# Transformer decoder layer with attention, context mixing and routed expert feed-forward

A Trainium2 kernel in raw Bass, and a series of changes to it. Each change is traced through the code, then its result is given.

The kernel unrolls a slot loop from `FIRST_SLOT` to `LAST_SLOT` in which every engine works on 16 batches of 128 tokens, and `chain_steps` tells each engine which of eight chain steps of which batch falls in a slot. The PE accumulates in PSUM, the DVE and ACT take results out and normalise, the Pool adds biases, computes inverse roots and scatters token rows to the experts, and the sync queue moves weights and tiles. Most per-batch buffers have two halves picked by `b % 2`. All order between engines comes from counting semaphores, and waits on a count such as `b + 1` tie each consumer to its producer.

## The inputs

The reference program's inputs, by name, type and shape:

~~~text
x: float32 [16, 128, 128]
ctx_1024: float32 [16, 120, 128]
L0_attn_wq_c: float32 [128]
L0_attn_wq_b: float32 [128]
L0_attn_wk_c: float32 [128]
L0_attn_wk_b: float32 [128]
L0_attn_wv_c: float32 [128]
L0_attn_wv_b: float32 [128]
L0_attn_wo_c: float32 [128]
L0_attn_wo_b: float32 [128]
L0_xattn_w_sim: float32 [384]
L0_xattn_b_sim: float32 [1]
L0_xattn_W_qv: float32 [512, 128]
L0_xattn_b_qv: float32 [128]
L0_ffn_gate_w: float32 [8, 128]
L0_ffn_gate_b: float32 [8]
L0_ffn_w1: float32 [8, 128, 512]
L0_ffn_b1: float32 [8, 512]
L0_ffn_w3: float32 [8, 128, 512]
L0_ffn_b3: float32 [8, 512]
L0_ffn_w2: float32 [8, 256, 128]
L0_ffn_b2: float32 [8, 128]
L0_ffn_sw1: float32 [128, 512]
L0_ffn_sb1: float32 [512]
L0_ffn_sw3: float32 [128, 512]
L0_ffn_sb3: float32 [512]
L0_ffn_sw2: float32 [256, 128]
L0_ffn_sb2: float32 [128]
~~~

## The kernel

This version passes the check below. Parts that the changes do not touch are left out, as marked.

~~~python
from contextlib import ExitStack
import numpy as np
import concourse.bass as bass
from concourse import mybir
F32 = mybir.dt.float32
F32R = mybir.dt.float32r
BF16 = mybir.dt.bfloat16
I32 = mybir.dt.int32
ALU = mybir.AluOpType
ACT = mybir.ActivationFunctionType
AX = mybir.AxisListType
P = 128
B = 16
D = 128
NC = 120
NC1 = NC + 1
H, HD = 16, 8
E = 8
I2, I = 512, 256
G4 = 4
NG = B // G4
U = 4
HG = H // U
RQ = 3 * HD
RM = RQ + 2
SCALE = float(HD) ** -0.5
EPS = 1e-5
ALPHA, LIMIT = 1.702, 7.0
BIG = 1e30
SG = 2
NA = B - G4 * SG
NR = (2 * B * P + E * (P - 1)) // P
NE = (2 * (NG - 1) * G4 * P - E * (P - 1)) // P
NT = NR + NA
BROWS = ((E + 1) * I2 // P, (E + 1) * I2 // P, (E + 1) * D // P)
LEAD = 7
GROUP_STEPS = {-4: 0, -2: 1, 2: 2}
SPILL_SLOTS = (-1, 3)
FIRST_SLOT, LAST_SLOT = -G4 * U - 4, 72
EARLY = (7,)
MIDDLE = (5, 6)
PREP_SLOT = -11
X_SLOTS = {-7: 1, 1: 2, 9: 3}
BIAS_SLOTS = {7: 0, 11: 1, 15: 2}
SHARED_SLOT, SHARED_SLOTS, SHARED_DOWN = 25, 20, 9
PAD_LOAD = 11
LAST_ROUTING = {6: (0,), 7: (1,), 8: (2,), 9: (3,), 10: (4, 5), 11: (6,), 12: (7,), 13: (8,)}
LAST_COUNT, LAST_TILES = 11, 14
LAST_SCATTER = {3: (0, 1), 4: (2,), 5: (3,), 6: (4, 5), 7: (6,), 8: (7,)}
RING, XRING = 4, 8
XW = D + 2
CAP = B * P + P
DUMMY = E * CAP
TOKENS = B * P
SMALL = 10
LATE_COUNT, COUNT_STEP = 7, 13
ROUTE_STEPS = 10
UP_SLOTS = {**{15 + 4 * e: e for e in range(E - 2)}, 67: E - 2, 68: E - 1}
DOWN_SLOTS = {17 + 4 * k: (2 * k, 2 * k + 1) for k in range(E // 2)}
ROUTE_SLOT = 25
FFN_SLOT = 67
EARLY_TILES = ROUTE_SLOT + G4 * U * (NG - 2) + ROUTE_STEPS - 1
def decoder_layer(nc, x, ctx_1024, wq_c, wq_b, wk_c, wk_b, wv_c, wv_b, wo_c, wo_b, w_sim, b_sim, W_qv, b_qv,
                  gate_w, gate_b, w1, b1, w3, b3, w2, b2, sw1, sb1, sw3, sb3, sw2, sb2, out):
    circ_scr = nc.dram_tensor("circ_scr", (4, 2 * D), F32)
    bias_scr = nc.dram_tensor("bias_scr", (3, sum(BROWS), P), BF16)
    parts_scr = nc.dram_tensor("parts_scr", (NG, 2, H, 3, HD, G4 * P), F32)
    xs = nc.dram_tensor("xs", (DUMMY + P, XW), F32)
    ys = nc.dram_tensor("ys", (2 * TOKENS, D), F32)
    ctx = ExitStack()
    with ctx:
        def sb(name, shape, dt=F32):
            return ctx.enter_context(nc.sbuf_tensor(name, shape, dt))
        def ps(name, shape):
            return ctx.enter_context(nc.psum_tensor(name, shape, F32))
        def sem(name):
            return ctx.enter_context(nc.semaphore(name))
# ... lines 78 to 93 left out
        bo_row = sb("bo_row", [P, D])
        bqv_row = sb("bqv_row", [P, D])
        gateb_row = sb("gateb_row", [P, E])
        ctx_sb = sb("ctx_sb", [NC1, B, D])
        wqv = sb("wqv", [P, 4, D])
        wsim = sb("wsim", [P, 3])
        bsim = sb("bsim", [P, 1])
# ... lines 101 to 112 left out
        X = sb("X", [P, B, D])
        X2 = sb("X2", [P, B, XW])
        X2T = sb("X2T", [P, 2, P])
        XT = sb("XT", [P, 2, G4 * P])
# ... lines 117 to 123 left out
        PT = sb("PT", [P, 4, HG * P])
        negmax = sb("negmax", [P, 2, H])
        max_pad = sb("max_pad", [P, P], F32R)
        max_parts = max_pad[:, 0:2 * H].rearrange("p (k h) -> p k h", k=2)
        ident_r = sb("ident_r", [P, P], F32R)
        maxT = sb("maxT", [2 * H, 2, P])
        inv_den = sb("inv_den", [P, 2, P])
        attnT = sb("attnT", [P, 2, P])
        XB = sb("XB", [P, 2, D])
        R = sb("R", [P, 2, D])
        stats = sb("stats", [P, 2, 6])
        meanvar = sb("meanvar", [P, 2, 2])
        vareps = sb("vareps", [P, 2])
        rstd = sb("rstd", [P, 2])
        stats2 = sb("stats2", [P, 2, 6])
        meanvar2 = sb("meanvar2", [P, 2, 2])
        vareps2 = sb("vareps2", [P, 2])
        rstd2 = sb("rstd2", [P, 2])
        X1 = sb("X1", [P, 2, D])
        X1T = sb("X1T", [P, 2, P])
        X1B = sb("X1B", [P, 2, D])
        Aexp = sb("Aexp", [P, 2, NC])
        Asum = sb("Asum", [P, 2])
        Ainv = sb("Ainv", [P, 2])
        A = sb("A", [P, 2, NC1])
        AT = sb("AT", [NC1, 2, P])
        top = sb("top", [1, 2])
        batt = sb("batt", [P, 2, P])
        batt_sum = sb("batt_sum", [1, 2])
        batt_inv = sb("batt_inv", [P, 2])
        batt_col = sb("batt_col", [P, 2])
        hqT = sb("hqT", [P, 2, P])
        hq_x = sb("hq_x", [P, 2, P])
        hc = sb("hc", [P, 2])
        wx = sb("wx", [P, 2, D])
        logit = sb("logit", [P, B, E])
        rexp = sb("rexp", [P, G4, E])
        biased = sb("biased", [P, G4, E])
        cand = sb("cand", [P, G4, E])
# ... lines 163 to 185 left out
        XR = sim_add[:].rearrange("p b j -> p (b j)")[:, 0:XRING * XW].rearrange("p (r x) -> p r x", r=XRING)
        XH = sb("XH", [P, 2, 3 * P])
# ... lines 188 to 196 left out
        YO = sim_rhs[:].rearrange("p b j -> p (b j)")[:, 0:RING * D].rearrange("p (r x) -> p r x", r=RING)
        Z = X
        Y = [t[:].bitcast(F32).rearrange("p k j (c n) -> p (k j c) n", n=D) for t in (Qst, Kst)]
# ... lines 200 to 212 left out
        s_circ = sem("s_circ")
        s_small = sem("s_small")
        s_qkb = sem("s_qkb")
        s_ctx = sem("s_ctx")
# ... lines 217 to 234 left out
        c_pool = sem("c_pool")
        c_ident = sem("c_ident")
        c_flip = sem("c_flip")
        circ_ps, circ_sb = sem("circ_ps"), sem("circ_sb")
        c_zero = sem("c_zero")
        c_kdiag = sem("c_kdiag")
        c_v = sem("c_v")
        c_pad = sem("c_pad")
        c_identr = sem("c_identr")
        c_bias = sem("c_bias")
        xT_ps, xT_sb = sem("xT_ps"), sem("xT_sb")
        qk_ps, hi_sb, lo_sb = sem("qk_ps"), sem("hi_sb"), sem("lo_sb")
        v_ps, v_sb = sem("v_ps"), sem("v_sb")
        xb_sb = sem("xb_sb")
        s_ps, max_sb = sem("s_ps"), sem("max_sb")
        mx_parts = sem("mx_parts")
        mxT_ps, mxT_sb = sem("mxT_ps"), sem("mxT_sb")
        sT_ps, p_sb, pv_ps = sem("sT_ps"), sem("p_sb"), sem("pv_ps")
        inv_sb, attn_sb = sem("inv_sb"), sem("attn_sb")
        o_ps, mv_sb, ve_sb, rs_sb, x1_sb = (sem(n) for n in ("o_ps", "mv_sb", "ve_sb", "rs_sb", "x1_sb"))
        x1T_ps, x1T_sb, x1b_sb = sem("x1T_ps"), sem("x1T_sb"), sem("x1b_sb")
        sim_ps, nm_sb, ae_sb, ai_sb, a_sb = (sem(n) for n in ("sim_ps", "nm_sb", "ae_sb", "ai_sb", "a_sb"))
        aT_ps, top_sb, be_sb, bi_sb, aT_sb = (sem(n) for n in ("aT_ps", "top_sb", "be_sb", "bi_sb", "aT_sb"))
        hq_ps, hq_sb, hqx_sb = sem("hq_ps"), sem("hq_sb"), sem("hqx_sb")
        hc_ps, hc_sb, wx_sb = sem("hc_ps"), sem("hc_sb"), sem("wx_sb")
        x2_ps, mv2_sb, ve2_sb, rs2_sb, x2_sb = (sem(n) for n in ("x2_ps", "mv2_sb", "ve2_sb", "rs2_sb", "x2_sb"))
        x2T_ps, x2T_sb = sem("x2T_ps"), sem("x2T_sb")
        gwT_ps, gwT_sb = sem("gwT_ps"), sem("gwT_sb")
        cT_ps, cT_sb, sr_sb = (sem(n) for n in ("cT_ps", "cT_sb", "sr_sb"))
        bias_step = sem("bias_step")
        lg_ps, lg_sb, rt, rlog_sb, rexp_sb, picked, cnt_ps, cnt_sb, slots_sb, tab_sb, pad_sb, marked = (
            sem(n) for n in ("lg_ps", "lg_sb", "rt", "rlog_sb", "rexp_sb", "picked", "cnt_ps", "cnt_sb", "slots_sb", "tab_sb", "pad_sb", "marked"))
        t_ps, xh_sb, a_ps, b_ps, up1_sb, prod_sb = (sem(n) for n in ("t_ps", "xh_sb", "a_ps", "b_ps", "up1_sb", "prod_sb"))
        g_sb, lin_gate_sb, th_sb, h_sb, y_ps, y_sb = (sem(n) for n in ("g_sb", "lin_gate_sb", "th_sb", "h_sb", "y_ps", "y_sb"))
        f1_sb, f3_sb, fs_sb, fm_sb, fv_sb, fr_sb, fo_sb, fo2_sb = (
            sem(n) for n in ("f1_sb", "f3_sb", "fs_sb", "fm_sb", "fv_sb", "fr_sb", "fo_sb", "fo2_sb"))
        block = ctx.enter_context(nc.Block())
        def chain_steps(n):
            t, j = n // U, n % U
            found = [(t - 2, 4 + j)] + ([(t - 3, 8)] if j == 0 else [])
            if j:
                found.append((t - 1, j))
            return [(b, k) for b, k in found if 0 <= b < B]
        def group_step(n):
            for g in range(NG):
                if n - G4 * U * (g - 1) in GROUP_STEPS:
                    return g, GROUP_STEPS[n - G4 * U * (g - 1)]
            return None
        def count_step(g):
            return COUNT_STEP if g < NG - 2 else LATE_COUNT
        def scatter_slot(g):
            return G4 * U * g + ROUTE_SLOT + count_step(g) + 3
        def scatters(g, n):
            i = n - scatter_slot(g)
            if g == NG - 2 and i >= G4:
                return [k for k in (2 * i - G4, 2 * i - G4 + 1) if k < 2 * G4]
            return [i] if 0 <= i < 2 * G4 else []
        def logit_bank(b):
            return pM[:, 0:E] if b < B - 2 else pX[:, b % 2, 0:E]
        def count_bank(g):
            return pM[:, 0:2 * G4 * E] if g < NG - 1 else pX[:, 1, 0:2 * G4 * E]
        def sum_bank(b):
            g, c = divmod(b, G4)
            if g == NG - 1 and c >= 2:
                return pT[:, 0, (c - 2) * D:(c - 1) * D]
            return (pX, pS)[g // 2][:, g % 2, c * D:(c + 1) * D]
        def sum_pieces(g):
            first = g * G4
            if g < NG - 1:
                return [((pX, pS)[g // 2][:, g % 2, :], slice(first, first + G4))]
            return [(pS[:, 1, 0:2 * D], slice(first, first + 2)), (pT[:, 0, 0:2 * D], slice(first + 2, first + G4))]
        def shared_batch(pos):
            return G4 * SG + pos
        def shared_use(n):
            g, i = divmod(n - SHARED_SLOT, SHARED_SLOTS)
            if not 0 <= g < SG or i % 2 or i == 16:
                return None
            return (g, 8) if i == 2 * SHARED_DOWN else (g, i // 2)
        def x2T(b):
            return x2_of[b // G4][:, qcols(b)] if b < G4 * SG else X2T[:, b % 2, :]
        def scat_sem(g):
            return s_scat_last if g == NG - 1 else s_scat
        def qcols(b):
            return slice((b % G4) * P, (b % G4 + 1) * P)
        @block.sync
        def _(sp):
# ... lines 321 to 323 left out
            def load_x(g):
                sp.dma_start(X[:, G4 * g:G4 * g + G4, :], x[G4 * g:G4 * g + G4].rearrange("b s d -> s b d")).then_inc(s_x[g], 16)
# ... lines 326 to 332 left out
            small = [(bv_row[:], bass.AP(wv_b.tensor, 0, [[0, P], [1, D]])), (bo_row[:], bass.AP(wo_b.tensor, 0, [[0, P], [1, D]])),
                     (bqv_row[:], bass.AP(b_qv.tensor, 0, [[0, P], [1, D]])), (gateb_row[:], bass.AP(gate_b.tensor, 0, [[0, P], [1, E]])),
                     (wqv[:], W_qv.rearrange("(k p) n -> p k n", p=P)),
                     (bsim[0:1, :], b_sim.rearrange("(p o) -> p o", o=1)), (gw_sb[:], gate_w)]
            small += [(wsim[:, k:k + 1], w_sim[k * P:(k + 1) * P].rearrange("(p o) -> p o", o=1)) for k in range(3)]
            for to, src in small:
                sp.dma_start(to, src).then_inc(s_small, 16)
            def spill(g, i):
                sp.wait_ge(lo_sb, 2 * g + i + 1)
                for r, part in enumerate(((0, 0, 1), (0, 1, 0))[i]):
                    sp.dma_start(parts_scr.ap()[g, i, :, r], (qk_hi, qk_lo)[part][:, i, :].bitcast(F32)).then_inc(s_parts[i], 16)
            def parts_of(b, i, hg, batches=1):
                return parts_scr.ap()[b // G4, i, U * hg:U * (hg + 1), :, :, (b % G4) * P:(b % G4 + batches) * P].rearrange(
                    "h r d n -> (r d) h n")
            def q_stack(h):
# ... lines 348 to 355 left out
            def k_stack(h):
                if h >= 2:
                    sp.wait_ge(sT_ps, 2 * U * (h - 1))
                sp.wait_ge(s_parts[1], 48 * (h // 2 + 1))
                for hg in range(HG):
                    sp.dma_start(Kst[32 * hg:32 * hg + RQ, h % 2, :, :].bitcast(F32),
                                 parts_of(2 * h, 1, hg, 2)).then_inc(s_kst[h % 2], 16)
# ... lines 363 to 387 left out
            def up_weights(e, done):
                a, c = (w1[e], w3[e]) if e < E else (sw1, sw3)
                sp.dma_start(W1[:, e * I2:(e + 1) * I2], a).then_inc(done, 16)
                sp.dma_start(W3[:, e * I2:(e + 1) * I2], c).then_inc(done, 16)
            def down_weights(e, done):
                sp.dma_start(W2[:, e * I:(e + 1) * I].rearrange("p (k n) -> p k n", k=2),
                             (w2[e] if e < E else sw2).rearrange("(k p) n -> p k n", p=P)).then_inc(done, 16)
            def load(r):
                row = sp.value_load(row_of[0:1, bass.ds(r, 1)], min_val=0, max_val=DUMMY)
# ... lines 397 to 478 left out
        def _(pool):
            pool.memset(bsim[:], 0.0).then_inc(c_zero, 1)
            pool.memset(ident[:], 0.0).then_inc(c_ident, 1)
            pool.memset(ctx_sb[0:1], 0.0).then_inc(c_pad, 1)
            pool.memset(flip, 0.0).then_inc(c_flip, 1)
            pool.memset(ones[:], 1.0)
            pool.memset(pad_row[:], 0.0).then_inc(c_zero, 1)
            pool.wait_ge(c_ident, 1)
            pool.affine_select(out=ident[:], in_=ident[:], compare_op=ALU.not_equal, fill=1.0, base=0,
                               pattern=[[-1, P]], channel_multiplier=1).then_inc(c_ident, 1)
            pool.wait_ge(c_flip, 1)
            pool.affine_select(out=flip, in_=flip, compare_op=ALU.not_equal, fill=1.0, base=1 - P,
# ... lines 491 to 522 left out
            def root(ag, ve, rs, mv, out_ve, out_rs, b):
                p = b % 2
                pool.wait_ge(ag, 2 * (b + 1))
                pool.tensor_scalar(out_ve[:, p:p + 1], mv[:, p, 1:2], EPS, None, ALU.add).then_inc(ve, 1)
                pool.wait_ge(ve, b + 1)
                pool.tensor_tensor(out_rs[:, p:p + 1], out_ve[:, p:p + 1], neg_half[:], ALU.pow).then_inc(rs, 1)
            def mark(g, k):
                if k == 0:
                    pool.wait_ge(slots_sb, g + 1)
                    pool.wait_ge(x2_sb, G4 * (g + 1))
                else:
                    pool.wait_ge(scat_sem(g), 16 * G4 * (2 * g + 1 if g < NG - 1 else 1))
                rows = X2[:, g * G4:(g + 1) * G4, :]
                pool.tensor_copy(rows[:, :, D:D + 1].rearrange("p b o -> p (b o)").bitcast(I32), dest[:, k, g * G4:(g + 1) * G4])
# ... lines 537 to 539 left out
            def scatter(g, i):
                k, b = i // G4, g * G4 + i % G4
                if i % G4 == 0:
                    mark(g, k)
                pool.indirect_dma_start(xs.ap(), bass.IndirectOffsetOnAxis(ap=slot[:, k, b:b + 1], axis=0),
                                        X2[:, b, :], None).then_inc(scat_sem(g), 16)
            def add_shared(g):
                if g < SG:
                    pool.wait_ge(f_out, 9 * (g + 1))
                else:
                    pool.wait_ge(y_sb, G4 * (g - SG + 1))
                pool.tensor_tensor(Z[:, g * G4:(g + 1) * G4, :], Z[:, g * G4:(g + 1) * G4, :], X2[:, g * G4:(g + 1) * G4, 0:D],
                                   ALU.add).then_inc(f1_sb, 1)
            for n in range(FIRST_SLOT, LAST_SLOT + 1):
                for b, k in chain_steps(n):
                    p = b % 2
                    if k == 1:
                        root(mv_sb, ve_sb, rs_sb, meanvar, vareps, rstd, b)
                    elif k == 2:
                        pool.wait_ge(x1_sb, b + 1)
                        if b >= 2:
                            pool.wait_ge(x2_ps, b - 1)
                        pool.tensor_tensor(X1B[:, p, :], X1[:, p, :], bqv_row[:], ALU.add).then_inc(x1b_sb, 1)
                    elif k == 5:
                        pool.wait_ge(hq_sb, b + 1)
                        pool.tensor_tensor(hq_x[:, p, :], X1T[:, p, :], hqT[:, p, :], ALU.mult).then_inc(hqx_sb, 1)
                    elif k == 7:
                        root(mv2_sb, ve2_sb, rs2_sb, meanvar2, vareps2, rstd2, b)
                for g in range(NG - 1):
                    for i in scatters(g, n):
                        scatter(g, i)
                if n % U == 0 and 0 <= n // U < B:
                    b = n // U
                    if b == 0:
                        pool.wait_ge(s_small, 16 * SMALL)
                    if b % G4 == 0:
                        pool.wait_ge(s_x[b // G4], 16)
                    if b >= 2:
                        pool.wait_ge(o_ps, b - 1)
                    pool.tensor_tensor(XB[:, b % 2, :], X[:, b, :], bo_row[:], ALU.add).then_inc(xb_sb, 1)
                for g in range(SG):
                    if n == SHARED_SLOT + SHARED_SLOTS * g + 2 * SHARED_DOWN + 4:
                        add_shared(g)
                if n == 24:
                    pool.wait_ge(s_biasf, 96)
                    pool.tensor_copy(bparts[:, 0, :], bias_f[:]).then_inc(bias_step, 1)
                    for part in (1, 2):
                        pool.wait_ge(bias_step, 2 * part - 1)
                        pool.tensor_tensor(bias_f[:], bias_f[:], bparts[:, part - 1, :], ALU.subtract).then_inc(bias_step, 1)
                        pool.wait_ge(bias_step, 2 * part)
                        pool.tensor_copy(bparts[:, part, :], bias_f[:]).then_inc(bias_step, 1)
            def place(i):
                pool.wait_ge(y_sb, NA + 1 + i)
                pool.indirect_dma_start(ys.ap(), bass.IndirectOffsetOnAxis(ap=XR[:, i % XRING, D:D + 1].bitcast(I32), axis=0),
                                        YO[:, i % RING, :], None, bounds_check=2 * TOKENS - 1,
                                        oob_is_err=False).then_inc(s_ysc[i % RING], 16)
            for g in range(SG, NG):
                add_shared(g)
# ... lines 598 to 613 left out
        def _(act):
            def context(q):
                act.wait_ge(cT_ps, q + 1)
                act.wait_ge(sr_sb, q + 1)
                act.activation(sim_add[:, 4 * q:4 * q + 4, :], pX[:, q % 2, 0:4 * NC1].rearrange("p (b j) -> p b j", b=4)[:, :, 1:NC1],
                               ACT.Identity, bias=bsim[:], scale=wsim[:, 1:2]).then_inc(cT_sb, 1)
            def group(g, k):
                if k == 0:
# ... lines 622 to 624 left out
                    act.copy(XT[:, g % 2, :], pM[:]).then_inc(xT_sb, 1)
                else:
                    i = k - 1
                    if g == 0 and k == 1:
# ... lines 629 to 634 left out
            def exps(u):
                act.wait_ge(sT_ps, u + 1)
                if u >= 3:
                    act.wait_ge(pv_ps, u - 2)
                act.activation(PT[:, u % 3, :], pT[:, 0, :], ACT.Exp, scale=SCALE).then_inc(p_sb, 1)
            def chain(b, k):
                p = b % 2
                if k == 2:
                    act.wait_ge(x1T_ps, b + 1)
                    act.copy(X1T[:, p, :], pX[:, p, 0:P]).then_inc(x1T_sb, 1)
                elif k == 3:
                    act.wait_ge(nm_sb, b + 1)
# ... lines 647 to 685 left out
            def copy_logits(b):
                act.wait_ge(lg_ps, b + 1)
                act.copy(logit[:, b, :], logit_bank(b)).then_inc(lg_sb, 1)
            def front(n):
# ... lines 690 to 709 left out
                if shared_use(n - 1):
                    shared_up(*shared_use(n - 1))
            def tile(m, p, i, first=False, tanh=True, up=True, y=True):
                act.wait_ge(t_ps, m + 2)
                if first:
# ... lines 715 to 731 left out
            def tile_static(m):
                tile(m, m % 2, m - 2 - NA, first=m < 2, tanh=1 <= m <= NT, up=0 <= m < NT, y=m >= 2)
            def route_exp(g):
                act.wait_ge(rlog_sb, g + 1)
                act.activation(rexp[:], logit[:, g * G4:(g + 1) * G4, :], ACT.Exp).then_inc(rexp_sb, 1)
            act.wait_ge(c_ident, 2)
            act.copy(ident_r[:], ident[:]).then_inc(c_identr, 1)
            for n in range(FIRST_SLOT, LAST_SLOT + 1):
                if n == PREP_SLOT:
# ... lines 741 to 762 left out
        def _(dve):
            def context(q):
                dve.wait_ge(cT_ps, q + 1)
                dve.tensor_scalar(sim_rhs[:, 4 * q:4 * q + 4, :], pX[:, q % 2, 0:4 * NC1].rearrange("p (b j) -> p b j", b=4)[:, :, 1:NC1],
                                  wsim[:, 2:3], wsim[:, 0:1], ALU.mult, ALU.add).then_inc(sr_sb, 1)
            def group(g, k):
                if k:
                    i = k - 1
                    dve.wait_ge(hi_sb, 2 * g + i + 1)
                    dve.scalar_tensor_tensor(out=qk_lo[:, i, :], in0=pM[:], scalar=qk_bias[:, i:i + 1],
                                             in1=qk_hi[:, i, :].bitcast(F32), op0=ALU.add, op1=ALU.subtract).then_inc(lo_sb, 1)
            def values(b):
                dve.wait_ge(v_ps, b + 1)
# ... lines 776 to 782 left out
            def row_max(u):
# ... lines 784 to 788 left out
                if j == U - 1:
# ... lines 790 to 796 left out
                    dve.tensor_tensor(max_parts[:, 1, :], negmax[:, b % 2, :], max_parts[:, 0, :].bitcast(F32),
                                      ALU.subtract).then_inc(mx_parts, 1)
            def denominators(b):
                dve.wait_ge(pv_ps, U * (b + 1))
                dve.reciprocal(inv_den[:, b % 2, :], pO[:, P:2 * P]).then_inc(inv_sb, 1)
            def attention_out(b):
                p = b % 2
                dve.wait_ge(inv_sb, b + 1)
                dve.tensor_tensor(attnT[:, p, :], pO[:, 0:P], inv_den[:, p, :], ALU.mult).then_inc(attn_sb, 1)
            def norm_stats(b, st, mv, s_src, s_mv):
                p = b % 2
                dve.wait_ge(s_src, b + 1)
                dve.bn_stats(st[:, p, :], pX[:, p, 0:D]).then_inc(s_mv, 1)
                dve.wait_ge(s_mv, 2 * b + 1)
                dve.bn_aggr(mv[:, p, :], st[:, p, :]).then_inc(s_mv, 1)
            def chain_a(b, k):
                p = b % 2
                if k == 1:
                    norm_stats(b, stats, meanvar, o_ps, mv_sb)
                elif k == 3:
                    dve.wait_ge(sim_ps, b + 1)
                    dve.tensor_reduce(out=A[:, p, 0:1], in_=pX[:, p, 0:NC], axis=AX.X, op=ALU.max,
                                      negate=True).then_inc(nm_sb, 1)
                elif k == 4:
                    dve.wait_ge(aT_ps, b + 1)
                    dve.tensor_reduce(out=top[:, p:p + 1], in_=pX[0:1, p, 0:P], axis=AX.X, op=ALU.min).then_inc(top_sb, 1)
                elif k == 6:
                    dve.wait_ge(hc_sb, b + 1)
                    dve.scalar_tensor_tensor(out=wx[:, p, :], in0=wqv[:, 3, :], scalar=hc[:, p:p + 1], in1=wqv[:, 0, :],
                                             op0=ALU.mult, op1=ALU.add).then_inc(wx_sb, 1)
                elif k == 7:
                    norm_stats(b, stats2, meanvar2, x2_ps, mv2_sb)
            def chain_b(b, k):
                p = b % 2
                if k == 1:
                    dve.wait_ge(rs_sb, b + 1)
                    dve.tensor_scalar(X1[:, p, :], pX[:, p, 0:D], meanvar[:, p, 0:1], rstd[:, p:p + 1], ALU.subtract,
                                      ALU.mult).then_inc(x1_sb, 1)
                elif k == 3:
                    dve.wait_ge(ae_sb, b + 1)
                    dve.reciprocal(Ainv[:, p:p + 1], Asum[:, p:p + 1]).then_inc(ai_sb, 1)
                    dve.wait_ge(ai_sb, b + 1)
                    dve.tensor_scalar(A[:, p, 1:NC1], Aexp[:, p, :], Ainv[:, p:p + 1], None, ALU.mult).then_inc(a_sb, 1)
                elif k == 7:
                    dve.wait_ge(rs2_sb, b + 1)
                    dve.tensor_scalar(X2[:, b, 0:D], pX[:, p, 0:D], meanvar2[:, p, 0:1], rstd2[:, p:p + 1], ALU.subtract,
                                      ALU.mult).then_inc(x2_sb, 1)
            def front(n):
                steps = chain_steps(n)
# ... lines 846 to 852 left out
                for b, k in steps:
                    if k not in EARLY:
                        chain_a(b, k)
                if n % U == 0 and 1 <= n // U <= B:
                    denominators(n // U - 1)
                for b, k in steps:
                    if k == 4:
# ... lines 860 to 862 left out
                        dve.reciprocal(batt_inv[0:1, b % 2:b % 2 + 1], batt_sum[:, b % 2:b % 2 + 1]).then_inc(bi_sb, 1)
                if n % U == 0 and 1 <= n // U <= B:
                    attention_out(n // U - 1)
                if group_step(n):
                    group(*group_step(n))
                if n % U == U - 1 and 0 <= (n + 1) // U < B:
                    values((n + 1) // U)
            def shared_products(g, i):
                c, step = i // 4, i % 4
                done = 9 * g + i
                if i < 8 and step == 1:
                    if g == 0 and c == 0:
                        dve.wait_ge(s_bcol, 32)
                    dve.wait_ge(f_ps, done + 1)
# ... lines 877 to 880 left out
                    dve.tensor_scalar(lin_g, lin_g, LIMIT, None, ALU.min).then_inc(f_g, 1)
                elif i < 8 and step == 3:
                    dve.wait_ge(f_ps, done + 1)
                    dve.wait_ge(f_out, done)
# ... lines 885 to 912 left out
            def link(ins):
                steps_done[0] += 1
                ins.then_inc(rt, 1)
                dve.wait_ge(rt, steps_done[0])
            def over_e(t):
                return t[:].rearrange("p (b o) -> p b o", o=1).to_broadcast([P, G4, E])
            def of_e(t):
                return bass.AP(t, 0, [[E, P], [0, G4], [1, E]])
            def over_k(t):
                return bass.AP(t, 0, [[G4 * E, P], [0, 2], [E, G4], [1, E]])
            def largest(g):
# ... lines 924 to 927 left out
                link(dve.tensor_reduce(out=rtop[:], in_=here, axis=AX.X, op=ALU.max))
                dve.tensor_tensor(here, here, over_e(rtop), ALU.subtract).then_inc(rlog_sb, 1)
            def choose_a(src):
                link(dve.tensor_reduce(out=rtop[:], in_=src[:], axis=AX.X, op=ALU.max))
                link(dve.tensor_tensor(cand[:], src[:], over_e(rtop), ALU.is_ge))
                link(dve.tensor_tensor(cand[:], cand[:], of_e(iota8), ALU.mult))
            def choose_b(k):
                link(dve.tensor_reduce(out=rtop[:], in_=cand[:], axis=AX.X, op=ALU.min))
                link(dve.tensor_tensor(pick[:, k], of_e(iota8), over_e(rtop), ALU.is_equal))
            def softmax_and_bias(g):
                dve.wait_ge(rexp_sb, g + 1)
                link(dve.tensor_reduce(out=rtop[:], in_=rexp[:], axis=AX.X, op=ALU.add))
                link(dve.reciprocal(rinv[:], rtop[:]))
                link(dve.tensor_tensor(biased[:], rexp[:], over_e(rinv), ALU.mult))
                link(dve.tensor_tensor(biased[:], biased[:], of_e(gateb_row), ALU.add))
            def weights(g):
                link(dve.tensor_tensor(picked_of[:], pick[:], over_k(rexp), ALU.mult))
                link(dve.tensor_reduce(out=weight_f[:], in_=picked_of[:], axis=AX.X, op=ALU.add))
                link(dve.scalar_tensor_tensor(out=weight[:, :, g * G4:(g + 1) * G4], in0=weight_f[:], scalar=0.5,
                                              in1=bass.AP(rinv, 0, [[G4, P], [0, 2], [1, G4]]), op0=ALU.mult, op1=ALU.mult))
# ... lines 948 to 954 left out
            def choice_rows(g):
                dve.wait_ge(cnt_sb, g + 1)
                link(dve.tensor_tensor(picked_of[:], pick[:], over_k(cand), ALU.mult))
                link(dve.tensor_reduce(out=slot_f[:], in_=picked_of[:], axis=AX.X, op=ALU.add))
                dve.tensor_copy(slot[:, :, g * G4:(g + 1) * G4], slot_f[:]).then_inc(slots_sb, 1)
            def padding_rows():
                dve.tensor_copy(pad_start[:], first_row[0:1, G4, :]).then_inc(pad_sb, 1)
            def round_tiles(half):
                link(dve.tensor_tensor(total[:], first_row[:, G4, :], region[:], ALU.subtract))
                link(dve.tensor_scalar(tiles[:], total[:], 1.0 / P, half, ALU.mult, ALU.add))
                link(dve.tensor_scalar(tiles[:], tiles[:], float(3 << 22), None, ALU.add))
                link(dve.tensor_scalar(tiles[:], tiles[:], float(3 << 22), None, ALU.subtract))
            def first_tiles():
                link(dve.tensor_tensor_scan(tiles_cum[:], ones[:, 0:E], tiles[:], 0.0, ALU.mult, ALU.add))
                link(dve.tensor_tensor(total[:], tiles_cum[:], tiles[:], ALU.subtract))
                link(dve.memset(start[:, E:E + 1], float(DUMMY)))
                link(dve.scalar_tensor_tensor(out=start[:, 0:E], in0=total[:], scalar=float(-P), in1=region[:], op0=ALU.mult, op1=ALU.add))
# ... lines 972 to 978 left out
            def late_counts():
                round_tiles((P - 1) / (2.0 * P))
                link(dve.tensor_tensor(tiles[:], tiles[:], used[:], ALU.subtract))
            def late_tiles():
                first_tiles()
                link(dve.scalar_tensor_tensor(out=start[:, 0:E], in0=used[:], scalar=float(P), in1=start[:, 0:E], op0=ALU.mult, op1=ALU.add))
                link(dve.tensor_tensor(step[:], start[:, 1:E + 1], start[:, 0:E], ALU.subtract))
            def tile_experts(first, n):
                link(dve.tensor_tensor(past[:, 0:n], iota_t[:, 0:n].rearrange("p (t o) -> p t o", o=1).to_broadcast([1, n, E]),
                                       bass.AP(tiles_cum, 0, [[E, 1], [0, n], [1, E]]), ALU.is_ge))
                link(dve.tensor_reduce(out=tab_f[:, 0:n], in_=past[:, 0:n], axis=AX.X, op=ALU.add))
                link(dve.tensor_scalar(expert_of[:, NA + first:NA + first + n], tab_f[:, 0:n], float(E - 1), None, ALU.min))
            def tile_rows(first, n):
                link(dve.tensor_tensor(past_step[:, 0:n], past[:, 0:n], bass.AP(step, 0, [[E, 1], [0, n], [1, E]]), ALU.mult))
                link(dve.tensor_reduce(out=row_f[:, 0:n], in_=past_step[:, 0:n], axis=AX.X, op=ALU.add))
                link(dve.scalar_tensor_tensor(out=row_f[:, 0:n], in0=row_f[:, 0:n], scalar=start[0:1, 0:1], in1=iota_rows[:, 0:n],
                                              op0=ALU.add, op1=ALU.add))
                dve.tensor_scalar(row_of[:, first:first + n], row_f[:, 0:n], float(DUMMY), None, ALU.min).then_inc(tab_sb, 1)
# ... lines 997 to 1029 left out
            for n in range(FIRST_SLOT, LAST_SLOT + 1):
                if n == PREP_SLOT:
                    dve.wait_ge(s_small, 16 * SMALL)
                    for q in range(4):
                        context(q)
# ... lines 1035 to 1072 left out
        def _(pe):
            issued = {"qk": 0, "v": 0, "x": 0, "m": 0, "l": 0, "c": 0}
            def projections_free():
                for s, k in ((xT_sb, "x"), (lo_sb, "qk"), (v_sb, "v"), (mxT_sb, "m"), (lg_sb, "l"), (cnt_sb, "c")):
                    if issued[k]:
                        pe.wait_ge(s, issued[k])
            def group(g, k):
                projections_free()
                if k == 0:
                    pe.wait_ge(s_x[g], 16)
                    pe.wait_ge(c_ident, 2)
                    for c in range(G4):
                        mm = pe.transpose(pM[:, c * P:(c + 1) * P], X[:, g * G4 + c, :], ident[:])
# ... lines 1086 to 1096 left out
            def values(b):
                projections_free()
                pe.matmul(pM[:, 0:D], XT[:, (b // G4) % 2, qcols(b)], circ[:, 2, :], start=True, stop=True).then_inc(v_ps, 1)
                issued["v"] += 1
# ... lines 1101 to 1117 left out
            def weighted_values(u):
# ... lines 1119 to 1129 left out
                for hg in range(HG):
                    mm = pe.matmul(pO[32 * hg:32 * hg + 32, P:2 * P], head_ones[:, j, :], PT[:, u % 3, hg * P:(hg + 1) * P],
                                   start=False, stop=(j == U - 1), skip_group_check=True)
                mm.then_inc(pv_ps, 1)
            def max_transposes(b):
# ... lines 1135 to 1140 left out
            def logits(b):
                pe.wait_ge(x2T_sb, b + 1)
                if b < B - 2:
                    projections_free()
                    issued["l"] += 1
                pe.matmul(logit_bank(b), x2T(b), gwT[:], start=True, stop=True).then_inc(lg_ps, 1)
            def counts(g):
                pe.wait_ge(picked, g + 1)
                if g < NG - 1:
                    projections_free()
                    issued["c"] += 1
                else:
                    pe.wait_ge(lg_sb, B)
                picks = both[:].rearrange("p b e -> p (b e)")
                pe.matmul(count_bank(g)[:, 0:G4 * E], before[:], picks, start=True, stop=True)
                pe.matmul(count_bank(g)[:, G4 * E:2 * G4 * E], ones[:], picks, start=True, stop=True).then_inc(cnt_ps, 1)
            def chain(b, k):
                p = b % 2
                if k == 1:
                    if b >= 2:
                        pe.wait_ge(x2T_sb, b - 1)
                    else:
                        pe.wait_ge(cT_sb, 4)
                    pe.wait_ge(xb_sb, b + 1)
                    pe.matmul(pX[:, p, 0:D], ident[:], XB[:, p, :], start=True, stop=False)
                    pe.wait_ge(attn_sb, b + 1)
                    pe.matmul(pX[:, p, 0:D], attnT[:, p, :], circ[:, 3, :], start=False, stop=True).then_inc(o_ps, 1)
                elif k == 2:
                    pe.wait_ge(x1_sb, b + 1)
                    pe.transpose(pX[:, p, 0:P], X1[:, p, :], ident[:]).then_inc(x1T_ps, 1)
                elif k == 3:
                    pe.wait_ge(x1T_sb, b + 1)
                    pe.wait_ge(sr_sb, 4)
                    pe.matmul(pX[:, p, 0:NC], X1T[:, p, :], sim_rhs[:, b, :], start=True, stop=False)
                    pe.matmul(pX[:, p, 0:NC], ones[:], sim_add[:, b, :], start=False, stop=True).then_inc(sim_ps, 1)
                elif k == 4:
                    pe.wait_ge(a_sb, b + 1)
                    pe.transpose(pX[0:NC1, p, 0:P], A[:, p, :], ident[:]).then_inc(aT_ps, 1)
                elif k == 5:
                    pe.wait_ge(aT_sb, b + 1)
                    pe.wait_ge(s_ctx, 16)
                    pe.matmul(pX[:, p, 0:P], ctx_sb[:, b, :], AT[:, p, :], start=True, stop=True)
                    pe.wait_ge(bi_sb, b + 1)
                    pe.matmul(pX[:, p, P:P + 1], batt[:, p, :], batt_inv[:, p:p + 1], start=True, stop=True).then_inc(hq_ps, 1)
                elif k == 6:
                    pe.wait_ge(hq_sb, b + 1)
                    pe.matmul(pX[:, p, 0:1], X1[:, p, :], batt_col[:, p:p + 1], start=True, stop=True).then_inc(hc_ps, 1)
                elif k == 7:
                    pe.wait_ge(hc_sb, b + 1)
                    pe.wait_ge(x1b_sb, b + 1)
                    pe.matmul(pX[:, p, 0:D], ident[:], X1B[:, p, :], start=True, stop=False)
                    pe.wait_ge(wx_sb, b + 1)
                    pe.wait_ge(hqx_sb, b + 1)
                    pe.matmul(pX[:, p, 0:D], X1T[:, p, :], wx[:, p, :], start=False, stop=False)
                    pe.matmul(pX[:, p, 0:D], hqT[:, p, :], wqv[:, 1, :], start=False, stop=False)
                    pe.matmul(pX[:, p, 0:D], hq_x[:, p, :], wqv[:, 2, :], start=False, stop=True).then_inc(x2_ps, 1)
                elif k == 8:
                    pe.wait_ge(x2_sb, b + 1)
                    pe.transpose(pX[:, p, 0:P], X2[:, b, 0:D], ident[:]).then_inc(x2T_ps, 1)
            def front(n):
                steps = chain_steps(n)
                if group_step(n) and group_step(n)[1] == 0:
                    group(*group_step(n))
                if 0 <= n + LEAD < U * B:
                    scores(n + LEAD)
                if n >= -3 and n % U == 1 and (n + 3) // U < B:
                    max_transposes((n + 3) // U)
                for b, k in steps:
                    if k in EARLY:
# ... lines 1210 to 1212 left out
                for b, k in steps:
                    if k in MIDDLE:
                        chain(b, k)
                if n % 2 == 0 and 2 <= n <= U * B:
                    weighted_values(n - 2)
                    weighted_values(n - 1)
                for b, k in steps:
                    if k not in EARLY + MIDDLE:
                        chain(b, k)
                if n % U == 1 and 0 <= (n - 13) // U < B:
                    logits((n - 13) // U)
                if group_step(n) and group_step(n)[1]:
                    group(*group_step(n))
                if n % U == U - 1 and 0 <= (n + 1) // U < B:
                    values((n + 1) // U)
                for g in range(NG - 1):
# ... lines 1229 to 1232 left out
            def shared(g, i):
                if g == 0 and i == 0:
                    pe.wait_ge(s_w_shared, 48)
                if g or i:
# ... lines 1237 to 1239 left out
                if i == 8:
# ... lines 1241 to 1244 left out
                    for c in range(G4):
                        here = pT[:, 1, c * D:(c + 1) * D]
                        for k in range(2):
                            pe.matmul(here, hidT[k][:, c * P:(c + 1) * P], W2[:, E * I + k * D:E * I + (k + 1) * D], start=(k == 0),
                                      stop=False)
                        mm = pe.matmul(here, bias_rows[:, 2, :], bias3[:, E * D:(E + 1) * D], start=False, stop=True)
                    mm.then_inc(f_ps, 1)
# ... lines 1252 to 1269 left out
                def product(bank, W, k, done, free):
                    if m >= 2:
                        pe.wait_ge(free, m - 1)
                    pe.matmul(bank, XH[:, 1 - p, 2 * P:3 * P], W[:, bass.ds(e_up * I2, I2)], start=True, stop=False)
                    pe.matmul(bank, bias_rows[:, k, :], bias3[:, bass.ds(e_up * I2, I2)], start=False,
                              stop=True).then_inc(done, 1)
# ... lines 1276 to 1288 left out
            def expert(i):
                return pe.value_load(expert_of[0:1, bass.ds(i, 1)], min_val=0, max_val=E)
# ... lines 1291 to 1297 left out
            for n in range(FIRST_SLOT, LAST_SLOT + 1):
                if n == PREP_SLOT:
                    pe.wait_ge(s_small, 16 * SMALL)
                    pe.transpose(pX[:, 1, 0:E], gw_sb[:], ident[0:E, 0:E]).then_inc(gwT_ps, 1)
                    pe.wait_ge(c_pad, 1)
                    pe.wait_ge(s_ctx, 16)
# ... lines 1304 to 1326 left out
            for m in range(LAST_SLOT - FFN_SLOT + 1, NT + 2):
# ... lines 1328 to 1331 left out
                if m in (NA, NA + NE):
                    pe.wait_ge(tab_sb, 1 if m == NA else 2)
                if NA <= m < NA + NR:
                    experts[m] = expert(m)
# ... lines 1336 to 1350 left out
_INS = ["x", "ctx_1024", "L0_attn_wq_c", "L0_attn_wq_b", "L0_attn_wk_c", "L0_attn_wk_b", "L0_attn_wv_c", "L0_attn_wv_b",
# ... lines 1352 to 1354 left out
def kernel(**inputs):
# ... lines 1356 to 1359 left out
    for name in _INS:
        a = np.ascontiguousarray(inputs[name])
        arrays[f"in_{name}"] = a
        args.append(nc.dram_tensor(f"in_{name}", a.shape, mybir.dt.from_np(a.dtype), kind="ExternalInput").ap())
    args.append(nc.dram_tensor("out_0", (B, P, D), F32, kind="ExternalOutput").ap())
# ... lines 1365 to 1368 left out
~~~

## The check

Each version is built for the chip and then run in the instruction-level simulator with its race detector on. The run must end, and the outputs must be finite and agree with the reference within bounds. A version can fail by a data race (a PSUM bank conflict among them), a semaphore race, a deadlock, NaN or inf, wrong values, a read of memory that it has not written, or a refusal by the build. The simulator fills memory that was never written with NaN and refuses most reads of bytes that still belong to an earlier tile.

## Change 1, to the kernel above

~~~diff
--- before.py
+++ after.py
@@ -257,7 +257,7 @@
         aT_ps, top_sb, be_sb, bi_sb, aT_sb = (sem(n) for n in ("aT_ps", "top_sb", "be_sb", "bi_sb", "aT_sb"))
         hq_ps, hq_sb, hqx_sb = sem("hq_ps"), sem("hq_sb"), sem("hqx_sb")
         hc_ps, hc_sb, wx_sb = sem("hc_ps"), sem("hc_sb"), sem("wx_sb")
-        x2_ps, mv2_sb, ve2_sb, rs2_sb, x2_sb = (sem(n) for n in ("x2_ps", "mv2_sb", "ve2_sb", "rs2_sb", "x2_sb"))
+        x2_ps, r2_sb, mv2_sb, ve2_sb, rs2_sb, x2_sb = (sem(n) for n in ("x2_ps", "r2_sb", "mv2_sb", "ve2_sb", "rs2_sb", "x2_sb"))
         x2T_ps, x2T_sb = sem("x2T_ps"), sem("x2T_sb")
         gwT_ps, gwT_sb = sem("gwT_ps"), sem("gwT_sb")
         cT_ps, cT_sb, sr_sb = (sem(n) for n in ("cT_ps", "cT_sb", "sr_sb"))
@@ -557,8 +557,6 @@
                         root(mv_sb, ve_sb, rs_sb, meanvar, vareps, rstd, b)
                     elif k == 2:
                         pool.wait_ge(x1_sb, b + 1)
-                        if b >= 2:
-                            pool.wait_ge(x2_ps, b - 1)
                         pool.tensor_tensor(X1B[:, p, :], X1[:, p, :], bqv_row[:], ALU.add).then_inc(x1b_sb, 1)
                     elif k == 5:
                         pool.wait_ge(hq_sb, b + 1)
~~~

The change adds a semaphore `r2_sb` that no shown line uses, and drops the Pool's wait on `x2_ps` before it writes `X1B` in chain step 2. Two things are to be checked: whether the remaining wait on `x1_sb` orders that write after the PE's read of the same half of `X1B` two batches earlier, and whether the kernel's semaphores, `r2_sb` included, fit the number available.

The PE reads `X1B[:, p, :]` of batch b - 2 in the first matmul of chain step 7. For batch b the Pool overwrites that half after `pool.wait_ge(x1_sb, b + 1)`. That count follows `rs_sb`, which `root` raises after `mv_sb` has reached 2 * (b + 1), and `norm_stats` raises `mv_sb` only after `o_ps` has reached b + 1. The PE raises `o_ps` in step 1 of batch b.

`chain_steps` puts step 7 of batch b - 2 in slot 4b + 3 and step 1 of batch b in slot 4b + 5. The Trainium skill ("TensorE: Matmul & The Clock Gate") states that matmuls start and complete in program order. So the read has ended before `o_ps` reaches b + 1, and `x1_sb` alone orders the write.

The printed lines allocate 103 semaphores with `r2_sb` and use 20 more, such as four of `s_x` and four of `s_ysc`. These 123 stay below the 256 on the core, of which some are reserved; semaphores named in left-out lines alone are not in this count. Six names on the left match six strings, and no shown wait depends on `r2_sb`.

Verdict: it passes the check.

Result: the version passed the check.

## Change 2, to the kernel above

~~~diff
--- before.py
+++ after.py
@@ -141,7 +141,9 @@
         rstd2 = sb("rstd2", [P, 2])
         X1 = sb("X1", [P, 2, D])
         X1T = sb("X1T", [P, 2, P])
-        X1B = sb("X1B", [P, 2, D])
+        ones_b = sb("ones_b", [P, P], BF16)
+        bqv_part = sb("bqv_part", [P, D], BF16)
+        bqv3 = sb("bqv3", [P, D], BF16)
         Aexp = sb("Aexp", [P, 2, NC])
         Asum = sb("Asum", [P, 2])
         Ainv = sb("Ainv", [P, 2])
@@ -252,7 +254,8 @@
         sT_ps, p_sb, pv_ps = sem("sT_ps"), sem("p_sb"), sem("pv_ps")
         inv_sb, attn_sb = sem("inv_sb"), sem("attn_sb")
         o_ps, mv_sb, ve_sb, rs_sb, x1_sb = (sem(n) for n in ("o_ps", "mv_sb", "ve_sb", "rs_sb", "x1_sb"))
-        x1T_ps, x1T_sb, x1b_sb = sem("x1T_ps"), sem("x1T_sb"), sem("x1b_sb")
+        x1T_ps, x1T_sb = sem("x1T_ps"), sem("x1T_sb")
+        wqv_id, bqv_step = sem("wqv_id"), sem("bqv_step")
         sim_ps, nm_sb, ae_sb, ai_sb, a_sb = (sem(n) for n in ("sim_ps", "nm_sb", "ae_sb", "ai_sb", "a_sb"))
         aT_ps, top_sb, be_sb, bi_sb, aT_sb = (sem(n) for n in ("aT_ps", "top_sb", "be_sb", "bi_sb", "aT_sb"))
         hq_ps, hq_sb, hqx_sb = sem("hq_ps"), sem("hq_sb"), sem("hqx_sb")
@@ -555,16 +558,31 @@
                     p = b % 2
                     if k == 1:
                         root(mv_sb, ve_sb, rs_sb, meanvar, vareps, rstd, b)
-                    elif k == 2:
-                        pool.wait_ge(x1_sb, b + 1)
-                        if b >= 2:
-                            pool.wait_ge(x2_ps, b - 1)
-                        pool.tensor_tensor(X1B[:, p, :], X1[:, p, :], bqv_row[:], ALU.add).then_inc(x1b_sb, 1)
                     elif k == 5:
                         pool.wait_ge(hq_sb, b + 1)
                         pool.tensor_tensor(hq_x[:, p, :], X1T[:, p, :], hqT[:, p, :], ALU.mult).then_inc(hqx_sb, 1)
                     elif k == 7:
                         root(mv2_sb, ve2_sb, rs2_sb, meanvar2, vareps2, rstd2, b)
+                if n == 1:
+                    pool.wait_ge(s_small, 16 * SMALL)
+                    pool.wait_ge(c_ident, 2)
+                    pool.tensor_tensor(wqv[:, 0, :], wqv[:, 0, :], ident[:], ALU.add).then_inc(wqv_id, 1)
+                    pool.memset(ones_b[:], 1.0)
+                    pool.memset(bqv3[:], 0.0).then_inc(bqv_step, 1)
+                    pool.wait_ge(bqv_step, 1)
+                    pool.tensor_copy(bqv3[0:1], bqv_row[0:1]).then_inc(bqv_step, 1)
+                    pool.wait_ge(bqv_step, 2)
+                    pool.tensor_copy(bqv_part[:], bqv_row[:]).then_inc(bqv_step, 1)
+                    pool.wait_ge(bqv_step, 3)
+                    pool.tensor_tensor(bqv_row[:], bqv_row[:], bqv_part[:], ALU.subtract).then_inc(bqv_step, 1)
+                    pool.wait_ge(bqv_step, 4)
+                    pool.tensor_copy(bqv3[32:33], bqv_row[32:33]).then_inc(bqv_step, 1)
+                    pool.wait_ge(bqv_step, 5)
+                    pool.tensor_copy(bqv_part[:], bqv_row[:]).then_inc(bqv_step, 1)
+                    pool.wait_ge(bqv_step, 6)
+                    pool.tensor_tensor(bqv_row[:], bqv_row[:], bqv_part[:], ALU.subtract).then_inc(bqv_step, 1)
+                    pool.wait_ge(bqv_step, 7)
+                    pool.tensor_copy(bqv3[64:65], bqv_row[64:65]).then_inc(bqv_step, 1)
                 for g in range(NG - 1):
                     for i in scatters(g, n):
                         scatter(g, i)
@@ -821,6 +839,8 @@
                     dve.wait_ge(aT_ps, b + 1)
                     dve.tensor_reduce(out=top[:, p:p + 1], in_=pX[0:1, p, 0:P], axis=AX.X, op=ALU.min).then_inc(top_sb, 1)
                 elif k == 6:
+                    if b == 0:
+                        dve.wait_ge(wqv_id, 1)
                     dve.wait_ge(hc_sb, b + 1)
                     dve.scalar_tensor_tensor(out=wx[:, p, :], in0=wqv[:, 3, :], scalar=hc[:, p:p + 1], in1=wqv[:, 0, :],
                                              op0=ALU.mult, op1=ALU.add).then_inc(wx_sb, 1)
@@ -1187,8 +1207,9 @@
                     pe.matmul(pX[:, p, 0:1], X1[:, p, :], batt_col[:, p:p + 1], start=True, stop=True).then_inc(hc_ps, 1)
                 elif k == 7:
                     pe.wait_ge(hc_sb, b + 1)
-                    pe.wait_ge(x1b_sb, b + 1)
-                    pe.matmul(pX[:, p, 0:D], ident[:], X1B[:, p, :], start=True, stop=False)
+                    if b == 0:
+                        pe.wait_ge(bqv_step, 8)
+                    pe.matmul(pX[:, p, 0:D], ones_b[:], bqv3[:], start=True, stop=False)
                     pe.wait_ge(wx_sb, b + 1)
                     pe.wait_ge(hqx_sb, b + 1)
                     pe.matmul(pX[:, p, 0:D], X1T[:, p, :], wx[:, p, :], start=False, stop=False)
~~~

The change drops `X1B`, adds `ident` into `wqv[:, 0, :]`, and brings in the bias by a matmul of `ones_b` with three BF16 parts in `bqv3`. Two things are to be checked: whether the waits on `bqv_step` and `wqv_id` cover every write that the PE and DVE then read, `ones_b` included, and whether `X1T`, `wx` and the rows of `bqv3` reproduce the former sum.

The Pool raises `bqv_step` eight times: the memset of `bqv3`, three row copies, two copies to `bqv_part` and two subtractions. The PE waits for 8 and the DVE for `wqv_id` at 1. Each core clears `bqv3` after setting `ones_b`, so count 1 covers both. Rows 0, 32 and 64 sum to the bias, and `ident` in `wx` makes `X1T` deliver `X1`. Both places hold.

The Pool's own sequence decides. `pool.tensor_copy(bqv3[64:65], bqv_row[64:65])` has one partition, the first of its instruction, so Q7 core 0 serves it, and no wait follows. `chain_steps` gives no batch before slot 5 and scatters begin at slot 41, so the next Pool instruction is the `XB` addition of slot 4. There b = 1, so none of its three waits applies.

In that addition core 4 reads partitions 64 to 79. The Trainium skill ("GPSIMD Engine Reference") states that consecutive Pool instructions are no barrier between the cores. Core 4 can start while core 0 still reads partition 64, and two cores reading one group of 16 partitions together can corrupt data or hang the Pool.

Verdict: it fails with a data race.

Result: the version failed with a data race.

~~~text
RaceCondition: Serialization hazard (Pool instruction with Q7 core 0 reading SBUF partitions 64-79 then Pool instruction with Q7 core 4 reading SBUF partitions 64-79): the earlier instruction is Pool instruction #50 and engine Pool is only synchronized with Pool instructions through #49 when the current instruction issues; two Q7 cores both reading, or both writing, the same 16 SBUF partitions at the same time can corrupt data and hang the Pool engine (seen on trn2 hardware). Make the Pool engine wait for the earlier instruction's completion before it issues the current one.
Earlier instruction:
I-1314 :  PL TensorCopy wait:S[bqv_step]>=7 out=[dt.bfloat16@bqv3_set+8192:[[128, 1], [1, 128]]] in=[dt.float32@bqv_row_set+8192:[[128, 1], [1, 128]]]  update:S[bqv_step]++1
Current instruction:
[cut]
~~~

## Change 3, on top of change 1

~~~diff
--- before.py
+++ after.py
@@ -257,7 +257,7 @@
         aT_ps, top_sb, be_sb, bi_sb, aT_sb = (sem(n) for n in ("aT_ps", "top_sb", "be_sb", "bi_sb", "aT_sb"))
         hq_ps, hq_sb, hqx_sb = sem("hq_ps"), sem("hq_sb"), sem("hqx_sb")
         hc_ps, hc_sb, wx_sb = sem("hc_ps"), sem("hc_sb"), sem("wx_sb")
-        x2_ps, r2_sb, mv2_sb, ve2_sb, rs2_sb, x2_sb = (sem(n) for n in ("x2_ps", "r2_sb", "mv2_sb", "ve2_sb", "rs2_sb", "x2_sb"))
+        x2_ps, mv2_sb, ve2_sb, rs2_sb, x2_sb = (sem(n) for n in ("x2_ps", "mv2_sb", "ve2_sb", "rs2_sb", "x2_sb"))
         x2T_ps, x2T_sb = sem("x2T_ps"), sem("x2T_sb")
         gwT_ps, gwT_sb = sem("gwT_ps"), sem("gwT_sb")
         cT_ps, cT_sb, sr_sb = (sem(n) for n in ("cT_ps", "cT_sb", "sr_sb"))
@@ -286,8 +286,8 @@
             return G4 * U * g + ROUTE_SLOT + count_step(g) + 3
         def scatters(g, n):
             i = n - scatter_slot(g)
-            if g == NG - 2 and i >= G4:
-                return [k for k in (2 * i - G4, 2 * i - G4 + 1) if k < 2 * G4]
+            if g == NG - 2:
+                return [2 * i, 2 * i + 1] if 0 <= i < G4 else []
             return [i] if 0 <= i < 2 * G4 else []
         def logit_bank(b):
             return pM[:, 0:E] if b < B - 2 else pX[:, b % 2, 0:E]
~~~

The change removes the semaphore `r2_sb` and makes `scatters` issue group `NG - 2`'s scatters two per slot from its first slot on. Two things are to be checked: whether each of the eight scatters is still issued exactly once and in order, and whether the waits in `mark` can be met at the earlier slots and still keep its writes to `X2` behind the scatters that read them.

`scatter_slot(2)` is 4 * 4 * 2 + 25 + 7 + 3 = 67. With `return [2 * i, 2 * i + 1] if 0 <= i < G4 else []`, slots 67 to 70 give (0, 1), (2, 3), (4, 5) and (6, 7). The slot loop runs to 72. All eight indices appear once and in rising order, and groups 0 and 1 still take the last `return`.

`mark(2, 0)` belongs to index 0 and stays in slot 67, with the same waits on `slots_sb` and `x2_sb`. `mark(2, 1)` belongs to index 4 and now stands in slot 69. It waits for `s_scat` at 16 * 4 * 5 = 320, which is 20 scatters of 16. Groups 0 and 1 issue 16 of them, in slots 41 to 48 and 57 to 64, and group 2 issues four in slots 67 and 68.

So the count needs only DMAs that the Pool has already issued, and it can be met. No other scatter on `s_scat` has been issued by then, so 320 means that all 20 have landed. The index write into `X2` therefore follows every scatter that reads the old index. No shown line uses `r2_sb`.

Verdict: it passes the check.

Result: the version passed the check.

## Change 4, on top of change 1

~~~diff
--- before.py
+++ after.py
@@ -141,7 +141,9 @@
         rstd2 = sb("rstd2", [P, 2])
         X1 = sb("X1", [P, 2, D])
         X1T = sb("X1T", [P, 2, P])
-        X1B = sb("X1B", [P, 2, D])
+        ones_b = sb("ones_b", [P, P], BF16)
+        bqv_part = sb("bqv_part", [P, D], BF16)
+        bqv3 = sb("bqv3", [P, D], BF16)
         Aexp = sb("Aexp", [P, 2, NC])
         Asum = sb("Asum", [P, 2])
         Ainv = sb("Ainv", [P, 2])
@@ -252,12 +254,13 @@
         sT_ps, p_sb, pv_ps = sem("sT_ps"), sem("p_sb"), sem("pv_ps")
         inv_sb, attn_sb = sem("inv_sb"), sem("attn_sb")
         o_ps, mv_sb, ve_sb, rs_sb, x1_sb = (sem(n) for n in ("o_ps", "mv_sb", "ve_sb", "rs_sb", "x1_sb"))
-        x1T_ps, x1T_sb, x1b_sb = sem("x1T_ps"), sem("x1T_sb"), sem("x1b_sb")
+        x1T_ps, x1T_sb = sem("x1T_ps"), sem("x1T_sb")
+        wqv_id, bqv_step = sem("wqv_id"), sem("bqv_step")
         sim_ps, nm_sb, ae_sb, ai_sb, a_sb = (sem(n) for n in ("sim_ps", "nm_sb", "ae_sb", "ai_sb", "a_sb"))
         aT_ps, top_sb, be_sb, bi_sb, aT_sb = (sem(n) for n in ("aT_ps", "top_sb", "be_sb", "bi_sb", "aT_sb"))
         hq_ps, hq_sb, hqx_sb = sem("hq_ps"), sem("hq_sb"), sem("hqx_sb")
         hc_ps, hc_sb, wx_sb = sem("hc_ps"), sem("hc_sb"), sem("wx_sb")
-        x2_ps, r2_sb, mv2_sb, ve2_sb, rs2_sb, x2_sb = (sem(n) for n in ("x2_ps", "r2_sb", "mv2_sb", "ve2_sb", "rs2_sb", "x2_sb"))
+        x2_ps, mv2_sb, ve2_sb, rs2_sb, x2_sb = (sem(n) for n in ("x2_ps", "mv2_sb", "ve2_sb", "rs2_sb", "x2_sb"))
         x2T_ps, x2T_sb = sem("x2T_ps"), sem("x2T_sb")
         gwT_ps, gwT_sb = sem("gwT_ps"), sem("gwT_sb")
         cT_ps, cT_sb, sr_sb = (sem(n) for n in ("cT_ps", "cT_sb", "sr_sb"))
@@ -555,14 +558,29 @@
                     p = b % 2
                     if k == 1:
                         root(mv_sb, ve_sb, rs_sb, meanvar, vareps, rstd, b)
-                    elif k == 2:
-                        pool.wait_ge(x1_sb, b + 1)
-                        pool.tensor_tensor(X1B[:, p, :], X1[:, p, :], bqv_row[:], ALU.add).then_inc(x1b_sb, 1)
                     elif k == 5:
                         pool.wait_ge(hq_sb, b + 1)
                         pool.tensor_tensor(hq_x[:, p, :], X1T[:, p, :], hqT[:, p, :], ALU.mult).then_inc(hqx_sb, 1)
                     elif k == 7:
                         root(mv2_sb, ve2_sb, rs2_sb, meanvar2, vareps2, rstd2, b)
+                if n == 1:
+                    pool.wait_ge(s_small, 16 * SMALL)
+                    pool.wait_ge(c_ident, 2)
+                    pool.tensor_tensor(wqv[:, 0, :], wqv[:, 0, :], ident[:], ALU.add).then_inc(wqv_id, 1)
+                    pool.memset(ones_b[:], 1.0)
+                    pool.memset(bqv3[:], 0.0).then_inc(bqv_step, 1)
+                    pool.wait_ge(bqv_step, 1)
+                    pool.tensor_copy(bqv3[0:1], bqv_row[0:1]).then_inc(bqv_step, 1)
+                    pool.tensor_copy(bqv_part[:], bqv_row[:]).then_inc(bqv_step, 1)
+                    pool.wait_ge(bqv_step, 3)
+                    pool.tensor_tensor(bqv_row[:], bqv_row[:], bqv_part[:], ALU.subtract).then_inc(bqv_step, 1)
+                    pool.wait_ge(bqv_step, 4)
+                    pool.tensor_copy(bqv3[32:33], bqv_row[32:33]).then_inc(bqv_step, 1)
+                    pool.tensor_copy(bqv_part[:], bqv_row[:]).then_inc(bqv_step, 1)
+                    pool.wait_ge(bqv_step, 6)
+                    pool.tensor_tensor(bqv_row[:], bqv_row[:], bqv_part[:], ALU.subtract).then_inc(bqv_step, 1)
+                    pool.wait_ge(bqv_step, 7)
+                    pool.tensor_copy(bqv3[64:65], bqv_row[64:65]).then_inc(bqv_step, 1)
                 for g in range(NG - 1):
                     for i in scatters(g, n):
                         scatter(g, i)
@@ -819,6 +837,8 @@
                     dve.wait_ge(aT_ps, b + 1)
                     dve.tensor_reduce(out=top[:, p:p + 1], in_=pX[0:1, p, 0:P], axis=AX.X, op=ALU.min).then_inc(top_sb, 1)
                 elif k == 6:
+                    if b == 0:
+                        dve.wait_ge(wqv_id, 1)
                     dve.wait_ge(hc_sb, b + 1)
                     dve.scalar_tensor_tensor(out=wx[:, p, :], in0=wqv[:, 3, :], scalar=hc[:, p:p + 1], in1=wqv[:, 0, :],
                                              op0=ALU.mult, op1=ALU.add).then_inc(wx_sb, 1)
@@ -1185,8 +1205,9 @@
                     pe.matmul(pX[:, p, 0:1], X1[:, p, :], batt_col[:, p:p + 1], start=True, stop=True).then_inc(hc_ps, 1)
                 elif k == 7:
                     pe.wait_ge(hc_sb, b + 1)
-                    pe.wait_ge(x1b_sb, b + 1)
-                    pe.matmul(pX[:, p, 0:D], ident[:], X1B[:, p, :], start=True, stop=False)
+                    if b == 0:
+                        pe.wait_ge(bqv_step, 8)
+                    pe.matmul(pX[:, p, 0:D], ones_b[:], bqv3[:], start=True, stop=False)
                     pe.wait_ge(wx_sb, b + 1)
                     pe.wait_ge(hqx_sb, b + 1)
                     pe.matmul(pX[:, p, 0:D], X1T[:, p, :], wx[:, p, :], start=False, stop=False)
~~~

The change replaces `X1B` by `ident` added into `wqv[:, 0, :]` and a matmul of `ones_b` with three BF16 bias parts in `bqv3`, and removes `r2_sb`. Two things are to be checked: whether the waits on `bqv_step` order every dependent Pool access to `bqv_row`, `bqv_part` and `bqv3`, and whether the PE's wait for 8 covers the writes of `ones_b` and `bqv3`.

`bqv_step` counts the memset of `bqv3` as 1, the row 0 copy and the first `bqv_part` copy as 2 and 3, a subtraction as 4, the row 32 copy and the second `bqv_part` copy as 5 and 6, a subtraction as 7 and the row 64 copy as 8. The waits for 1, 3, 4, 6 and 7 put each write before its dependent reader. For the PE, 8 takes all these increments, and each core sets `ones_b` before `bqv3`. The second place holds.

At the first place, two accesses without a data dependence collide. `pool.tensor_copy(bqv3[32:33], bqv_row[32:33])` has one partition, the first of its instruction, so Q7 core 0 serves it and reads partition 32. The next instruction, `pool.tensor_copy(bqv_part[:], bqv_row[:])`, follows with no wait, and there core 2 reads partitions 32 to 47.

The Trainium skill ("GPSIMD Engine Reference") says that a core does not wait for the others between Pool instructions. Cores 0 and 2 can read the same 16 partitions together, which can corrupt data or hang the Pool. The row 64 copy has the same fault before the `XB` addition of slot 4, but comes later in the queue.

Verdict: it fails with a data race.

Result: the version failed with a data race.

~~~text
RaceCondition: Serialization hazard (Pool instruction with Q7 core 0 reading SBUF partitions 32-47 then Pool instruction with Q7 core 2 reading SBUF partitions 32-47): the earlier instruction is Pool instruction #47 and engine Pool is only synchronized with Pool instructions through #46 when the current instruction issues; two Q7 cores both reading, or both writing, the same 16 SBUF partitions at the same time can corrupt data and hang the Pool engine (seen on trn2 hardware). Make the Pool engine wait for the earlier instruction's completion before it issues the current one.
Earlier instruction:
I-1307 :  PL TensorCopy wait:S[bqv_step]>=4 out=[dt.bfloat16@bqv3_set+4096:[[128, 1], [1, 128]]] in=[dt.float32@bqv_row_set+4096:[[128, 1], [1, 128]]]  update:S[bqv_step]++1
Current instruction:
[cut]
~~~
